# Last pass: output products split into two half-accumulations and rescheduled among the column builds and transposes, with matching changes to the scalar and vector engines

A Trainium2 kernel in raw Bass, reviewed for correctness before it was run.

## The reference

~~~python
import numpy as np
import jax
import jax.numpy as jnp
def _softmax(x, axis=-1):
    return jax.nn.softmax(x, axis=axis)
def _gelu(x):
    return jax.nn.gelu(x, approximate=True)
def _silu(x):
    return jax.nn.silu(x)
def _sigmoid(x):
    return jax.nn.sigmoid(x)
def _layernorm(x, axis=-1, eps=1e-05):
    m = jnp.mean(x, axis=axis, keepdims=True)
    v = jnp.var(x, axis=axis, keepdims=True)
    return (x - m) / jnp.sqrt(v + eps)
def _scatter_add(tgt, idx, src, axis=0):
    return tgt.at[idx].add(src)
def _segment_sum(src, seg, n):
    return jax.ops.segment_sum(src, seg, n)
kernel_name = 'mk_gnn_resnorm_d2_gnn_r32_1cd0ec'
def setup_inputs(seed: int=0):
    np.random.seed(seed)
    _w = jnp.asarray
    def _rec_inputs():
        import jax
        import jax.numpy as jnp
        _gk = jax.random.key(seed)
        x = -0.0003713 + 1 * jax.random.normal(jax.random.fold_in(_gk, 1), (3125, 128), jnp.float32)
        src = jax.random.randint(jax.random.fold_in(_gk, 2), (100000,), 0, 3125, jnp.int32)
        dst = jax.random.randint(jax.random.fold_in(_gk, 3), (100000,), 0, 3125, jnp.int32)
        _o = jnp.argsort(dst, stable=True)
        src = src[_o]
        dst = dst[_o]
        edge_weight = jax.random.uniform(jax.random.fold_in(_gk, 13), (100000,), jnp.float32, 0.0, 1)
        return (x, src, dst, edge_weight)
    x, src, dst, edge_weight = _rec_inputs()
    def _L0_gnn_setup():
        import jax, jax.numpy as jnp
        import numpy as np
        N_NODES = 3125
        N_EDGES = 20000
        D = 128
        L = 2
        def _layer_norm(h, g, b, eps=1e-05):
            mu = jnp.mean(h, axis=-1, keepdims=True)
            var = jnp.mean((h - mu) ** 2, axis=-1, keepdims=True)
            return (h - mu) * jax.lax.rsqrt(var + eps) * g + b
        key = jax.random.key(seed)
        ks = jax.random.split(key, 8)
        s = 1.0 / np.sqrt(D)
        return {'x': jax.random.normal(ks[0], (N_NODES, D), jnp.float32), 'edge_index': jax.random.randint(ks[1], (2, N_EDGES), 0, N_NODES, jnp.int32), 'Ws': jax.random.normal(ks[2], (L, D, D), jnp.float32) * s, 'bs': jax.random.normal(ks[3], (L, D), jnp.float32) * s, 'Wn': jax.random.normal(ks[4], (L, D, D), jnp.float32) * s, 'bn': jax.random.normal(ks[5], (L, D), jnp.float32) * s, 'Wa': jax.random.normal(ks[6], (L, 2 * D), jnp.float32) * s, 'ba': jax.random.normal(ks[7], (L,), jnp.float32) * s, 'gamma': jnp.ones((L, D), jnp.float32), 'beta': jnp.zeros((L, D), jnp.float32)}
    _L0_gnn_all = _L0_gnn_setup()
    _L0_gnn_in = {k: v for k, v in _L0_gnn_all.items() if k in ('Ws', 'bs', 'Wn', 'bn', 'Wa', 'ba', 'gamma', 'beta')}
    del _L0_gnn_all
    def _L1_gnn_setup():
        import jax, jax.numpy as jnp
        import numpy as np
        N = 3125
        E = 100000
        F_IN = 128
        C = 128
        key = jax.random.key(seed)
        k1, k2, k3, k4, k5, k6 = jax.random.split(key, 6)
        features = jax.random.normal(k1, (N, F_IN), dtype=jnp.float32)
        kernel = jax.random.normal(k2, (F_IN, C), dtype=jnp.float32) * (1.0 / np.sqrt(F_IN))
        bias = jax.random.normal(k3, (C,), dtype=jnp.float32) * 0.01
        edge_vals = jax.random.uniform(k4, (E,), dtype=jnp.float32)
        edge_row = jnp.sort(jax.random.randint(k5, (E,), 0, N, dtype=jnp.int32))
        edge_col = jax.random.randint(k6, (E,), 0, N, dtype=jnp.int32)
        return {'features': features, 'kernel': kernel, 'bias': bias, 'edge_vals': edge_vals, 'edge_row': edge_row, 'edge_col': edge_col}
    _L1_gnn_all = _L1_gnn_setup()
    _L1_gnn_in = {k: v for k, v in _L1_gnn_all.items() if k in ('kernel', 'bias')}
    del _L1_gnn_all
    return {'x': x, 'src': src, 'dst': dst, 'edge_weight': edge_weight, 'L0_gnn_Ws': _L0_gnn_in['Ws'], 'L0_gnn_bs': _L0_gnn_in['bs'], 'L0_gnn_Wn': _L0_gnn_in['Wn'], 'L0_gnn_bn': _L0_gnn_in['bn'], 'L0_gnn_Wa': _L0_gnn_in['Wa'], 'L0_gnn_ba': _L0_gnn_in['ba'], 'L0_gnn_gamma': _L0_gnn_in['gamma'], 'L0_gnn_beta': _L0_gnn_in['beta'], 'L1_gnn_kernel': _L1_gnn_in['kernel'], 'L1_gnn_bias': _L1_gnn_in['bias']}
def reference(x, src, dst, edge_weight, L0_gnn_Ws, L0_gnn_bs, L0_gnn_Wn, L0_gnn_bn, L0_gnn_Wa, L0_gnn_ba, L0_gnn_gamma, L0_gnn_beta, L1_gnn_kernel, L1_gnn_bias):
    import jax
    import jax.numpy as jnp
    def _L0_gnn_ref(x, edge_index, Ws, bs, Wn, bn, Wa, ba, gamma, beta):
        import jax, jax.numpy as jnp
        import numpy as np
        N_NODES = 3125
        N_EDGES = 20000
        D = 128
        L = 2
        def _layer_norm(h, g, b, eps=1e-05):
            mu = jnp.mean(h, axis=-1, keepdims=True)
            var = jnp.mean((h - mu) ** 2, axis=-1, keepdims=True)
            return (h - mu) * jax.lax.rsqrt(var + eps) * g + b
        num_nodes = x.shape[0]
        row, col = (edge_index[0], edge_index[1])
        for l in range(L):
            out_self = x @ Ws[l] + bs[l]
            neigh = x[row] @ Wn[l] + bn[l]
            logits = x[col] @ Wa[l, :D] + neigh @ Wa[l, D:] + ba[l]
            score = jax.nn.sigmoid(logits)[:, None]
            agg = jax.ops.segment_sum(neigh * score, col, num_segments=num_nodes)
            ssum = jax.ops.segment_sum(score, col, num_segments=num_nodes)
            h = jax.nn.gelu(out_self + agg / (ssum + 1e-06), approximate=False) + x
            x = _layer_norm(h, gamma[l], beta[l])
        return x
    def _L1_gnn_ref(features, kernel, bias, edge_vals, edge_row, edge_col):
        import jax, jax.numpy as jnp
        import numpy as np
        N = 3125
        E = 100000
        F_IN = 128
        C = 128
        h = features @ kernel
        msgs = edge_vals[:, None] * h[edge_col]
        out = jax.ops.segment_sum(msgs, edge_row, num_segments=features.shape[0])
        return jax.nn.relu(out + bias)
    edge_index = jnp.stack([src, dst])
    x = _layernorm(x + _L0_gnn_ref(x, edge_index, L0_gnn_Ws, L0_gnn_bs, L0_gnn_Wn, L0_gnn_bn, L0_gnn_Wa, L0_gnn_ba, L0_gnn_gamma, L0_gnn_beta), axis=-1)
    x = _layernorm(x + _L1_gnn_ref(x, L1_gnn_kernel, L1_gnn_bias, edge_weight, src, dst), axis=-1)
    return x
_drawn_inputs = setup_inputs
def setup_inputs(seed=0):
    import zlib
    import numpy as np
    out = dict(_drawn_inputs(seed))
    spreads = {'L0_gnn_gamma': (1.0, 0.2), 'L0_gnn_beta': (0.0, 0.1)}
    factors = {'L0_gnn_ba': 8.0, 'L1_gnn_bias': 8.0}
    for name, (base, spread) in spreads.items():
        noise = np.random.default_rng([zlib.crc32(name.encode()), seed]).standard_normal(out[name].shape)
        drawn = base * np.exp(spread * noise) if base else spread * noise
        out[name] = jnp.asarray(drawn.astype(out[name].dtype))
    for name, factor in factors.items():
        out[name] = (out[name] * factor).astype(out[name].dtype)
    return out
~~~

## The kernel before

This version passed the check below.

Parts that the change does not touch are left out, as marked.

~~~python
from contextlib import ExitStack
import concourse.bass as bass
from concourse import mybir
ALU = mybir.AluOpType
ACT = mybir.ActivationFunctionType
AX = mybir.AxisListType
F32 = mybir.dt.float32
F16 = mybir.dt.float16
BF16 = mybir.dt.bfloat16
I32 = mybir.dt.int32
U8 = mybir.dt.uint8
EPS_NORM = 1e-5
EPS_SCORE = 1e-6
ROUND = float(3 << 22)
def gnn_kernel(nc, x, src, dst, edge_weight, Ws, bs, Wn, bn, Wa, ba, gamma, beta, kernel1, bias1, out, all_edges=None):
    N, D = x.shape
    E = src.shape[0]
    L = Ws.shape[0]
    P = 125
    T = N // P
    K = E // P
    assert N == P * T and E == P * K and D == 128
    PASSES = L + 1
    all_edges = E if all_edges is None else all_edges
    PER_BANK = 4
    BANKFULS = -(-T // PER_BANK)
    NW = D + 2
    ONE, B = D, D + 1
    WIN = 2
    GW = 25
    GP = 26
    KEYS = WIN * T
    COLS = -(-N // (WIN * P))
    GROUPS = -(-N // (WIN * GW))
    SLOTS = 128
    HV = 128
    BLOCK = 32
    NBLK = E // BLOCK
    LASTB = (E - SLOTS) // BLOCK
    SPLIT = [(0, 10), (10, 20), (20, 25)]
    CW = COLS * P * WIN
    GC = GW * WIN
    JT = 5
    JC = JT * P
    READY = [-(-(j + 1) * JC // GC) for j in range(T // JT)]
    with ExitStack() as ctx:
        def sb(name, shape, dt=F32):
            return ctx.enter_context(nc.sbuf_tensor(name, shape, dt))
        def sem(name):
            return ctx.enter_context(nc.semaphore(name))
        ps = ctx.enter_context(nc.psum_tensor("ps", [128, 8, 512], F32))
# ... lines 52 to 87 left out
        NB = nb[0:P, 0:T * NW].rearrange("p (t d) -> p t d", d=NW)
        accT = xa[:, 0:N]
        KW = nb[:, 0:3 * KEYS * GP].bitcast(BF16).rearrange("q (s k j w) -> q s k j w", s=2, j=3, w=GP)
        tmp = ab[:].rearrange("p (t d) -> p t d", d=D)
        HI = hot[:, :, 0:HV, :]
        KEY = hot[:, :, HV:HV + KEYS, :]
# ... lines 94 to 96 left out
        S = [score_bufs[:, j * JC:(j + 1) * JC] for j in range(2)]
        PR = [score_bufs[:, 2 * JC:3 * JC], nb[0:P, T * NW:T * NW + JC]]
        flat = arena[:]
        class Carve:
            def __init__(self):
                self.at = 0
            def __call__(self, parts, n):
                self.at += n
                assert self.at <= 20352
                return flat[0:parts, self.at - n:self.at]
        cmp_ = flat[0:P, 0:T * COLS * P // 2 + 1].bitcast(BF16)[:, 0:T * COLS * P].rearrange("p (b w) -> p b w", b=T)
        cut = Carve()
# ... lines 109 to 111 left out
        C = flat[0:P, 0:-(-T * CW // 4)].bitcast(U8)[:, 0:T * CW].rearrange("p (r c) -> p r c", r=T)
        cut = Carve()
        W = [cut(P, T * 2 * P).rearrange("p (r c) -> p r c", r=T) for _ in range(2)]
# ... lines 115 to 140 left out
        COUNT_SPLIT = [(i * COLS * P // 4, (i + 1) * COLS * P // 4) for i in range(4)]
# ... lines 142 to 146 left out
        bidx = sb("bidx", [P, COLS], I32)
        assert NBLK == P * T
        node_table = nc.dram_tensor("node_table", [N, NW], F32).ap()
        h_table = nc.dram_tensor("h_table", [N, D], F32).ap()
        a_table = nc.dram_tensor("a_table", [N, 1], F32).ap()
        x1_table = nc.dram_tensor("x1_table", [N, D], F32).ap()
        blocks = nc.dram_tensor("edge_blocks", [LASTB + 1, 3 * SLOTS], I32).ap()
# ... lines 154 to 203 left out
        C_tev = sem("W_transposes_copied")
        C_o = sem("out_products_ready")
        C_add = sem("out_products_added")
        tab = sem("tables_written")
# ... lines 208 to 233 left out
        LOADS = 16 * (9 * L + 2)
        NJ = T // JT
        USES = [range(l * NJ, (l + 1) * NJ + (NJ if l == L - 1 else 0)) for l in range(L)]
        USES.append(range(USES[-1].stop, USES[-1].stop + BANKFULS))
        g_steps = [0]
        p_steps = [0]
# ... lines 240 to 242 left out
        RUN = 8
        MIX = {"vector": [0, 1, None, None], "tensor": [0, 1, 2, None, None], "scalar": [None, None, 0, 1, 2]}
        LEAD = 1
        assert GROUPS + LEAD <= 5 * COLS
        def steps_loop(eng, step, hook, mix=None, group=None, lead=0, peeled=()):
            for j in range(T // JT):
                G = READY[j] + lead
                hook(j, 0)
                extra = group is not None and j + 1 < T // JT and READY[j + 1] - READY[j] > RUN // 2 * 3
                if extra and mix[0] is not None:
                    whole(group, mix, G, G % 2)
                step(j * T, j, 0, (j * T) % 2, True)
                if extra and mix[0] is None:
                    whole(group, mix, G, G % 2)
                G += extra
# ... lines 258 to 269 left out
                                    m += 1
                                else:
                                    group(i * 2 + (G + u), (G + u) % 2, part)
                    body, count = (pair, RUN // 2) if group is None or j + 1 == T // JT else (mixed, RUN // 4)
                    start = 1 if h in peeled else 0
                    if start:
                        body(0)
                    with eng.Fori(start, count) as i:
                        body(i)
                    if body is mixed:
                        G += RUN // 2
                hook(j, 4)
        def whole(group, mix, G, slot):
            for part in mix:
                if part is not None:
                    group(G, slot, part)
        def first_groups(eng, group, mix, lead=0):
            first = READY[0] + lead
            with eng.Fori(0, first // 2) as i:
                whole(group, mix, i * 2, 0)
                whole(group, mix, i * 2 + 1, 1)
            for G in range(first // 2 * 2, first):
                whole(group, mix, G, G % 2)
        def WT(k, q):
            n = PER_BANK * P
            c0, c1 = q * n, min((q + 1) * n, T * P)
            if k < 3:
                return WT_flat[k][:, c0:c1]
            return WT_head[:, c0:c1] if q < 3 else score_bufs[:, c0 - 3 * n:c1 - 3 * n]
        LAST = COLS - 1
        LAST_C = LAST // 2
        LAST_G = GROUPS - 5 * LAST
        assert LAST % 2 == 0 and len(range(0, T, 2)) == COLS
        def columns_loop(eng, body):
            body(0, 0, "first")
            body(1, 0, "second")
            with eng.Fori(0, LAST_C - 1) as i:
                c = i + 1
                body(i * 2 + 2, c, "even")
                body(i * 2 + 3, c, "odd")
            body(LAST, LAST_C, "last")
        def behind_items(kind, ks=2):
            if kind == "first":
                return []
            items = []
            for q in range(BANKFULS):
                if kind == "odd" and q and q - 1 + EVEN_PRODUCTS < BANKFULS:
                    items.append(("product", q - 1 + EVEN_PRODUCTS))
                items += [("turn", q, k) for k in range(ks)]
                if kind == "even" and q % 2 and q // 2 < EVEN_PRODUCTS:
                    items.append(("product", q // 2))
                if kind == "last" and q:
                    items.append(("product", q - 1))
            if kind == "last":
                items.append(("product", BANKFULS - 1))
            return items
        EVEN_PRODUCTS = 3
        def groups_in(kind):
            return LAST_G if kind == "last" else 5
        def parity(kind):
            return 1 if kind in ("second", "odd") else 0
        def column_items(kind):
            builds = [("build", g, i) for g in range(groups_in(kind)) for i in range(3)]
            work, items, n = behind_items(kind), [], 0
            for m, b in enumerate(builds):
                items.append(b)
                upto = n if m % 3 != 1 else (m + 2) * len(work) // len(builds)
                items += work[n:upto]
                n = upto
            return items
        def products_in(kind, g):
            at, found = -1, []
            for item in column_items(kind):
                if item[0] == "build":
                    at = item[1]
                elif item[0] == "product" and at == g:
                    found.append(item[1])
            return found
        def span(q):
            return range(q * PER_BANK, min(T, (q + 1) * PER_BANK))
        FREE_A, FREE_AEV = 4, 3
        FREE_B = 2
        FREE_C, FREE_CEV, FREE_T, FREE_TEV, FREE_O, FREE_ADD = 4, 3, 14, 2, 7, 7
        NBU = -(-T // 3)
        U_ALL = NBU + 2 * BANKFULS
        def general_loads(sp, l):
            if l == 0:
                sp.wait_ge(A_ev, 3 * READY[0] + FREE_AEV)
                sp.dma_start(src_i, src.rearrange("(p k) -> p k", k=K)).then_inc(g_in, 16)
                sp.dma_start(dst_i, dst.rearrange("(p k) -> p k", k=K)).then_inc(g_in, 16)
                sp.dma_start(wgt, edge_weight.rearrange("(p k) -> p k", k=K)).then_inc(g_in, 16)
            if l < L:
                sp.wait_ge(nb_sb, (NBU + BANKFULS) * (l + 1))
                sp.dma_start(node_table.rearrange(hl, t=T), NB).then_inc(tab, 16)
                sp.wait_ge(a_sb, BANKFULS * (l + 1))
                sp.dma_start(a_table.rearrange("(o n) d -> o (n d)", o=1), ab[0:1, 0:N]).then_inc(tab, 16)
            else:
                sp.wait_ge(h_sb, BANKFULS)
                sp.dma_start(h_table.rearrange(tiles, p=P), so[:]).then_inc(tab, 16)
            sp.wait_ge(tab, 32 * (l + 1) if l < L else 32 * L + 16)
        @block.sync
        def _(sp):
            sp.dma_start(samp_i, dst.rearrange("(p b e) -> p b e", b=T, e=BLOCK)).then_inc(samp_in, 16)
            for f, a in enumerate((src, dst, edge_weight.bitcast(I32))):
                over = bass.AP(a.tensor, 0, [[BLOCK, LASTB + 1], [1, SLOTS]])
                sp.dma_start(blocks[:, f * SLOTS:(f + 1) * SLOTS], over).then_inc(blocks_out, 16)
            fast = is_fast(sp)
            for l in range(PASSES):
                with sp.If(fast == 0):
                    general_loads(sp, l)
                if l == L - 1:
                    sp.wait_ge(pre_gelu, l * T // JT)
                    sp.dma_start(x_in, x.rearrange(tiles, p=P)).then_inc(x0_in, 16)
                    sp.wait_ge(new_x, L * T // JT)
                    sp.dma_start(x1_table.rearrange(tiles, p=P), xs[:]).then_inc(x1_out, 16)
                    sp.wait_ge(x1_out, 16)
                    sp.dma_start(tmp, x1_table.rearrange(hl, t=T)).then_inc(x1_in, 16)
            for q in range(BANKFULS):
                t = span(q)
                sp.wait_ge(fin_ok, q + 1)
# ... lines 390 to 402 left out
        def pool_finish(pool, l):
# ... lines 404 to 414 left out
            for j in range(NJ - 1):
                y, u = of_group(xs, j), of_group(accum, j)
                pool.wait_ge(mean_ok, l * (NJ - 1) + j + 1)
                nc.gpsimd.tensor_tensor(u, u, of_group(so, j), ALU.add).then_inc(pre_gelu, 1)
                if l == L - 1 and j:
                    outer(j - 1)
                pool.wait_ge(gelu_ok, l * NJ + j + 1)
# ... lines 422 to 480 left out
            return nb[0:P, 0:T * NW].rearrange("p (t d) -> p t d", d=NW)[:, bass.ds(r, 1), c0:c1].rearrange("p o d -> p (o d)")
        def count_group_on(pe):
            def group(G, slot, i):
                w0, w1 = SPLIT[i]
                pe.wait_ge(A_hot, G + 1)
                pe.wait_ge(A_ev, G * 3 + (i + 1))
                for w in range(w0, w1):
                    last = pe.matmul(ps[:, 4 + i, (w - w0) * KEYS:(w - w0 + 1) * KEYS], HI[:, slot, :, w],
                                     KEY[:, slot, :, w], start=True, stop=True)
                last.then_inc(A_bank, 1)
            return group
        def attention_products(pe, l, group):
            pe.sem_inc(B_mm[l], FREE_B)
            def hook(j, h):
                if h == 0 and j >= 2:
                    pe.wait_ge(B_ev[l], j - 1)
            def step(n, j, r, slot, first):
                pe.wait_ge(B_p[l], n + 1 + FREE_B)
                for k in range(JT):
                    last = pe.matmul(ps[0:P, 2 * (j % 2) + k // 3, (k % 3) * (D + 1):(k % 3 + 1) * (D + 1)],
                                     PR[slot][:, k * P:(k + 1) * P], nb_row(r, 0, D + 1),
                                     start=(first and k % 3 == 0), stop=False, skip_group_check=True)
                last.then_inc(B_mm[l], 1)
            steps_loop(pe, step, hook, MIX["tensor"], group, LEAD)
        def last_products(pe):
            pe.sem_inc(C_bank, FREE_C)
            pe.sem_inc(C_t, FREE_T)
            pe.sem_inc(C_o, FREE_O)
            def build(G, slot, i):
                w0, w1 = SPLIT[i]
                pe.wait_ge(C_hot, G + 1)
                pe.wait_ge(C_ev, G * 3 + (i + 1))
                for w in range(w0, w1):
                    for j in range(3):
                        last = pe.matmul(ps[:, i, (w - w0) * KEYS:(w - w0 + 1) * KEYS], HI[:, slot, :, w],
                                         KW[:, slot, :, j, w], start=(j == 0), stop=(j == 2))
                last.then_inc(C_bank, 1)
            def turn(par, q, k, evacs, n, bank):
                pe.wait_ge(C_ev, evacs)
                pe.wait_ge(C_tev, n + 1)
                for r in span(q):
                    last = pe.transpose(ps[0:P, bank, (r % PER_BANK) * P:(r % PER_BANK + 1) * P],
                                        W[par][:, r, k * P:(k + 1) * P], ident[0:P, 0:P])
                last.then_inc(C_t, 1)
            def product(c, q, ks, turned):
                pe.wait_ge(C_tev, turned)
                if q == 0:
                    pe.wait_ge(C_h, c + 1)
                pe.wait_ge(C_add, c * 7 + (FREE_ADD + (q - 2 if q >= 3 else (0, -2, -1)[q])))
                n = len(span(q)) * P
                for k in range(ks):
                    last = pe.matmul(ps[:, 5 + q % 3, 0:n], hcur[:, k, :], WT(k, q), start=(k == 0), stop=(k == ks - 1))
                last.then_inc(C_o, 1)
            def column(s, c, kind):
                par = parity(kind)
                for item in column_items(kind):
                    if item[0] == "build":
                        g, i = item[1:]
                        build(s * 5 + g, (par + g) % 2, i)
                    elif item[0] == "turn":
                        q, k = item[1:]
                        turn(1 - par, q, k, s * 15 + FREE_CEV, (s - 1) * 14 + (2 * q + k), 3 + k)
                    else:
                        q = item[1]
                        product(c - 1, q, 4, (c - 1) * 28 + (14 + 2 * q + 2 + FREE_TEV))
            columns_loop(pe, column)
            for q in range(BANKFULS + 1):
                if q < BANKFULS:
                    turn(0, q, 0, LAST * 15 + 3 * LAST_G + FREE_CEV, LAST * 14 + q, 3 + q % 2)
                if q:
                    product(LAST_C, q - 1, 1, LAST * 14 + q + FREE_TEV)
            pe.wait_ge(C_add, 7 * (LAST_C + 1) + FREE_ADD)
            for q in range(BANKFULS):
                for r in span(q):
                    last = pe.transpose(ps[0:P, q, (r % PER_BANK) * D:(r % PER_BANK + 1) * D], accT[:, r * P:(r + 1) * P], ident[:])
                last.then_inc(C_back, 1)
        def general_products(pe, l):
            def chunk(k, first):
                pe.wait_ge(g_oh[l], k + 1)
                pe.wait_ge(g_msg[l], k + 2)
                for t in range(T):
                    last = pe.matmul(ps[0:P, t // PER_BANK, (t % PER_BANK) * D:(t % PER_BANK + 1) * D], onehot[:, t, :], msg,
                                     start=(first and t % PER_BANK == 0), stop=False, skip_group_check=True)
                if l < L:
                    last = pe.matmul(ps[0:P, 7, 0:T], oh_row, oh_s, start=first, stop=False, skip_group_check=True)
                last.then_inc(g_used[l], 1)
            pe.sem_inc(g_used[l], 1)
            chunk(0, True)
            with pe.Fori(1, K) as k:
                chunk(k, False)
        @block.tensor
        def _(pe):
            count_group = count_group_on(pe)
            pe.wait_ge(consts, 1)
            for b in range(T):
                pe.wait_ge(cmp_ok, b + 1)
                for i, (w0, w1) in enumerate(COUNT_SPLIT):
                    last = pe.matmul(ps[0:1, 4 + i, 0:w1 - w0], ones16[:], cmp_[:, b, w0:w1], start=(b == 0), stop=(b == T - 1))
            last.then_inc(row_ps, 1)
            def nodes(l):
                pe.wait_ge(x_in_s, 16)
                pe.wait_ge(consts, 2)
                if l:
                    pe.wait_ge(B_ev[l - 1], NJ)
                for q in range(BANKFULS):
                    if l == 0 and q == 4:
                        pe.wait_ge(row_sb, 2)
                        for c in range(COLS):
                            last = pe.matmul(ps[0:P, 7, c:c + 1], count_row[:, c * P:(c + 1) * P], ones[0:1, 0:1],
                                             start=True, stop=True)
                        last.then_inc(cnt_ok, 1)
                    if l:
                        pe.wait_ge(new_x, (l - 1) * NJ + span(q)[-1] // JT + 1)
                    for t in span(q):
                        last = pe.transpose(ps[:, q, (t % PER_BANK) * P:(t % PER_BANK + 1) * P], xs[:, t, :], ident[0:P, 0:P])
# ... lines 596 to 607 left out
                for u in range(U_ALL):
                    if u >= 7:
                        pe.wait_ge(nb_sb, (NBU + BANKFULS) * l + u - 6)
                    if u < NBU:
                        for r in range(3 * u, min(T, 3 * u + 3)):
                            last = pe.matmul(ps[0:P, u % 7, (r % 3) * NW:(r % 3 + 1) * NW], xT[:, r::T], wideN[:, l, :], start=True, stop=True)
                        last.then_inc(nb_ps, 1)
                    elif u < NBU + BANKFULS:
                        for t in span(u - NBU):
                            last = pe.matmul(ps[0:P, u % 7, (t % PER_BANK) * D:(t % PER_BANK + 1) * D], xT[:, t * P:(t + 1) * P],
# ... lines 618 to 627 left out
            for u in range(10):
                a, half = u // 2, u % 2
                pe.wait_ge(prep_ok[a], 1)
                if u >= 7:
                    pe.wait_ge(et_sb, u - 6)
                cs = range(8) if half == 0 else range(8, COLS)
                for j, c in enumerate(cs):
                    last = pe.transpose(ps[:, u % 7, :].bitcast(BF16)[:, j * 128:j * 128 + P], e_16[a][:, c, :], ident16[0:P, 0:P])
# ... lines 636 to 661 left out
            nc.scalar.activation(u, u, ACT.Gelu).then_inc(gelu_ok, 1)
        def count_copies_on(act):
            def group(G, slot, i):
                w0, w1 = SPLIT[i]
                act.wait_ge(A_bank, G * 3 + (i + 1 + FREE_A))
                n = (w1 - w0) * WIN
                nc.scalar.copy(C[:, :, bass.ds(G * GC + WIN * w0, n)] if not isinstance(G, int) else
                               C[:, :, G * GC + WIN * w0:G * GC + WIN * w0 + n],
                               ps[0:P, 4 + i, 0:n * T].rearrange("p (c r) -> p r c", r=T)).then_inc(A_ev, 1)
            return group
        def attention_scores(act, l, group):
            def hook(j, h):
                if h == 2 and j:
                    gelu(act, l, j - 1)
            def step(n, j, r, slot, first):
                act.wait_ge(B_p[l], n + 1)
                nc.scalar.activation(S[slot], ab[:, j * JC:(j + 1) * JC], ACT.Sigmoid, bias=nb_row(r, B, B + 1)).then_inc(B_s[l], 1)
            act.wait_ge(nb_sb, (NBU + BANKFULS) * (l + 1))
            act.wait_ge(a_sb, BANKFULS * (l + 1))
            steps_loop(act, step, hook, MIX["scalar"], group, peeled=(1,))
            gelu(act, l, NJ - 1)
        def last_copies(act):
            act.sem_inc(C_ev, FREE_CEV)
            act.sem_inc(C_tev, FREE_TEV)
            act.wait_ge(new_x, L * NJ)
            act.wait_ge(h_sb, BANKFULS)
            act.wait_ge(x1_out, 16)
            def build(G, g, par, i):
                w0, w1 = SPLIT[i]
                act.wait_ge(C_bank, G * 3 + (i + 1 + FREE_C))
                n = (w1 - w0) * WIN
                c0 = g * GC + WIN * w0
                nc.scalar.copy(W[par][:, :, c0:c0 + n], ps[0:P, i, 0:n * T].rearrange("p (c r) -> p r c", r=T)).then_inc(C_ev, 1)
            def turn(c, q, k, n, bank):
                act.wait_ge(C_t, n + (1 + FREE_T))
                act.wait_ge(C_o, c * 7 + (q + 1))
                m = len(span(q))
                nc.scalar.copy(WT(k % 4, q), ps[0:P, bank, 0:m * P]).then_inc(C_tev, 1)
            def rows_of_h(c, ks):
                act.wait_ge(C_o, c * 7 + FREE_O)
                h = so[:, bass.ds(c * 4, ks), :] if not isinstance(c, int) else so[:, 4 * c:4 * c + ks, :]
                nc.scalar.copy(hcur[:, 0:ks, :], h).then_inc(C_h, 1)
            def column(s, c, kind):
                par = parity(kind)
                if kind in ("even", "last"):
                    rows_of_h(c - 1, 4)
                if kind != "first":
                    act.wait_ge(C_t, s * 14)
                for item in column_items(kind):
                    if item[0] == "build":
                        g, i = item[1:]
                        build(s * 5 + g, g, par, i)
                    elif item[0] == "turn":
                        q, k = item[1:]
                        turn(c if par else c - 1, q, k if par else k + 2, (s - 1) * 14 + (2 * q + k), 3 + k)
            columns_loop(act, column)
            for q in range(BANKFULS):
                turn(LAST_C, q, 0, LAST * 14 + q, 3 + q % 2)
                if q == 0:
                    rows_of_h(LAST_C, 1)
        @block.scalar
        def _(act):
            act.dma_start(xs[:], x.rearrange(tiles, p=P)).then_inc(x_in_s, 16)
            for l in range(L):
                act.dma_start(wideN[:, l, 0:D], Wn[l]).then_inc(w_in, 16)
                act.dma_start(wideS[:, l, :], Ws[l]).then_inc(w_in, 16)
                act.dma_start(wa1[:, l:l + 1], Wa[l, 0:D].unsqueeze(1)).then_inc(w_in, 16)
                act.dma_start(wa2[:, l, :], Wa[l, D:2 * D].partition_broadcast(D)).then_inc(w_in, 16)
                act.dma_start(biasN[:, l, 0:D], bn[l].partition_broadcast(P)).then_inc(w_in, 16)
                act.dma_start(biasS[:, l, :], bs[l].partition_broadcast(P)).then_inc(w_in, 16)
                act.dma_start(ba_b[:, l:l + 1], ba[l:l + 1].partition_broadcast(P)).then_inc(w_in, 16)
                act.dma_start(gam[:, l, :], gamma[l].partition_broadcast(P)).then_inc(w_in, 16)
                act.dma_start(bet[:, l, :], beta[l].partition_broadcast(P)).then_inc(w_in, 16)
            act.dma_start(kern[:], kernel1).then_inc(w_in, 16)
            act.dma_start(bi1[:], bias1.partition_broadcast(P)).then_inc(w_in, 16)
            def nodes(l):
                for q in range(1, BANKFULS, 2):
                    n = len(span(q)) * P
                    act.wait_ge(xt_ps, l * BANKFULS + q + 1)
                    nc.scalar.copy(xT[:, q * PER_BANK * P:q * PER_BANK * P + n], ps[:, q, 0:n]).then_inc(xt_sa, 1)
                if l == L:
                    for q in range(BANKFULS):
                        t = span(q)
                        act.wait_ge(nb_ps, (NBU + BANKFULS) * L + q + 1)
                        nc.scalar.copy(so[:, t.start:t.stop, :], ps[0:P, q, 0:len(t) * D].rearrange("p (t d) -> p t d", d=D)).then_inc(h_sb, 1)
                    return
                act.wait_ge(w_in, LOADS)
                act.wait_ge(cmp_ok, T)
                for q in range(BANKFULS):
                    n = len(span(q)) * P
                    act.wait_ge(a_ps, l * BANKFULS + q + 1)
                    nc.scalar.activation(ab[:, q * PER_BANK * P:q * PER_BANK * P + n], ps[0:P, (q + NBU + BANKFULS) % 7, 0:n], ACT.Identity,
                                         bias=ba_b[:, l:l + 1]).then_inc(a_sb, 1)
            act.wait_ge(row_ps, 1)
            for i in (2, 3):
                w0, w1 = COUNT_SPLIT[i]
                last = nc.scalar.copy(count_row[:, w0:w1], ps[0:1, 4 + i, 0:w1 - w0])
            last.then_inc(row_sb, 1)
            nodes(0)
# ... lines 761 to 772 left out
            for u in range(10):
                if u == 4:
                    act.wait_ge(rest_ok, 2)
                    nc.scalar.copy(e_16[4], e_f[5]).then_inc(prep_ok[4], 1)
                a, half = u // 2, u % 2
                c0, c1 = (0, 8) if half == 0 else (8, COLS)
                act.wait_ge(et_ps, u + 1)
                nc.scalar.copy(edgesT[:, a, c0 * 5 * GP:c1 * 5 * GP].rearrange("q (c g w) -> q c g w", g=5, w=GP)[:, :, :, 0:GW],
# ... lines 781 to 865 left out
        def attention_weights(dve, l, link, group):
            dve.sem_inc(B_p[l], FREE_B)
            def pool_statistics(j, second):
                n = 2 if l == L - 1 else 1
                dve.wait_ge(res_ok, l * (NJ - 1) + n * j + second + 1)
                if n == 1 and j >= 2:
                    dve.wait_ge(new_x, j - 1)
                if second and j >= 1:
                    dve.wait_ge(new_x, l * NJ + j)
                statistics(dve, link, of_group(xs, j), use_of(l, j, second), JT)
            def mean(j):
                dve.wait_ge(B_mm[l], (j + 1) * T + FREE_B)
                parts = []
                for b, t, n in ((2 * (j % 2), j * JT, 3), (2 * (j % 2) + 1, j * JT + 3, 2)):
                    v = ps[0:P, b, 0:n * (D + 1)].rearrange("p (t d) -> p t d", d=D + 1)
                    parts.append((v[:, :, 0:D], v[:, :, D], t, n))
                finish_mean(dve, link, l, j, parts, B_ev[l], by_pool=j < NJ - 1)
            def hook(j, h):
                if h == 0 and group is not None:
                    dve.wait_ge(A_ev, 3 * READY[j] + FREE_AEV)
                if h == 1 and j:
                    mean(j - 1)
                    if l == L - 1 and j > 1:
                        pool_statistics(j - 2, 1)
                if h == 3 and j:
                    pool_statistics(j - 1, 0)
            def step(n, j, r, slot, first):
                dve.wait_ge(B_s[l], n + 1)
                dve.wait_ge(B_mm[l], n + 1)
                c = C[:, r, j * JC:(j + 1) * JC] if isinstance(r, int) else C[:, bass.ds(r, 1), j * JC:(j + 1) * JC].rearrange("p o c -> p (o c)")
                nc.vector.tensor_tensor(PR[slot], S[slot], c, ALU.mult).then_inc(B_p[l], 1)
            steps_loop(dve, step, hook, MIX["vector"], group, LEAD)
            mean(NJ - 1)
            if l == L - 1:
                pool_statistics(NJ - 2, 1)
            if l < L - 1:
                dve.wait_ge(new_x, l * NJ + NJ - 2)
            finish_residual(dve, link, l, NJ - 1)
            if l == L - 1:
                dve.wait_ge(new_x, l * NJ + NJ - 1)
            finish_norm(dve, link, l, NJ - 1)
            finish_outer(dve, l, NJ - 1)
        def last_onehots(dve):
            dve.sem_inc(C_add, FREE_ADD)
            def build(G, slot):
                dve.wait_ge(C_bank, G * 3 + 1)
                nc.vector.tensor_tensor(KEY[:, slot], gathered(1, G).to_broadcast([128, KEYS, GP]), iota_rep[:, 0:KEYS, :],
                                        ALU.is_equal).then_inc(C_key, 1)
                nc.vector.tensor_tensor(HI[:, slot], gathered(0, G).to_broadcast([128, HV, GP]), iota_rep[:], ALU.is_equal)
                dve.wait_ge(C_key, G + 1)
                nc.vector.tensor_tensor(KW[:, slot], KEY[:, slot].unsqueeze(2).to_broadcast([128, KEYS, 3, GP]),
                                        (edgesT[:, 2:5, G * GP:(G + 1) * GP] if isinstance(G, int) else edgesT[:, 2:5, bass.ds(G * GP, GP)]).unsqueeze(1).to_broadcast([128, KEYS, 3, GP]),
                                        ALU.mult).then_inc(C_hot, 1)
            def add(c, q):
                n = len(span(q)) * P
                part = accT[:, q * PER_BANK * P:q * PER_BANK * P + n]
                dve.wait_ge(C_o, c * 7 + (q + 1 + FREE_O))
                dve.wait_ge(C_add, c * 7 + (q + 1))
                nc.vector.tensor_tensor(part, part, ps[:, 5 + q % 3, 0:n], ALU.add).then_inc(C_add, 1)
            def column(s, c, kind):
                for g in range(groups_in(kind)):
                    build(s * 5 + g, (parity(kind) + g) % 2)
                    if g:
                        for q in products_in(kind, g - 1):
                            add(c - 1, q)
                    elif kind == "odd":
                        for q in products_in("even", 4):
                            add(c - 1, q)
                    elif kind == "last":
                        for q in products_in("odd", 4):
                            add(c - 2, q)
                    elif kind == "even":
                        assert not products_in("odd", 4)
            columns_loop(dve, column)
            for q in products_in("last", LAST_G - 1):
                add(LAST_C - 1, q)
            for q in range(BANKFULS):
                add(LAST_C, q)
        def general_sums(dve, l):
            def link(ins):
                ins.then_inc(g_chain, 1)
                g_steps[0] += 1
                dve.wait_ge(g_chain, g_steps[0])
            if l == 0:
                dve.wait_ge(g_in, 48)
                for ids, parts, m in ((src_i, src_hl, T), (dst_i, dst_tl, P)):
                    link(nc.vector.tensor_copy(parts[:, 1, :], ids))
                    link(nc.vector.tensor_scalar(parts[:, 0, :], parts[:, 1, :], -(m - 1) / 2, 1.0 / m, ALU.add, ALU.mult))
                    link(nc.vector.tensor_scalar(parts[:, 0, :], parts[:, 0, :], ROUND, -ROUND, ALU.add, ALU.add))
                    link(nc.vector.scalar_tensor_tensor(parts[:, 1, :], parts[:, 0, :], -float(m), parts[:, 1, :], ALU.mult, ALU.add))
            dve.sem_inc(g_msg[l], 1)
            g_i = src_i if l < L else dst_i
            row, blk = (dst_tl[:, 1, :], dst_tl[:, 0, :]) if l < L else (src_hl[:, 0, :], src_hl[:, 1, :])
            with dve.Fori(0, K) as k:
                nc.vector.tensor_copy(gidx, g_i[:, bass.ds(k, 1)]).then_inc(g_idx[l], 1)
                nc.vector.tensor_copy(aidx, dst_i[:, bass.ds(k, 1)]).then_inc(g_idx[l], 1)
                dve.wait_ge(g_used[l], k + 1)
                nc.vector.tensor_scalar(oh_row, iota_f[0:P, 0:P], row[:, bass.ds(k, 1)], None, ALU.is_equal).then_inc(g_hot[l], 1)
                nc.vector.tensor_scalar(oh_blk, iota_f[0:P, 0:T], blk[:, bass.ds(k, 1)], None, ALU.is_equal).then_inc(g_hot[l], 1)
                dve.wait_ge(g_hot[l], k * 2 + 2)
                nc.vector.tensor_tensor(onehot, oh_row.unsqueeze(1).to_broadcast([P, T, P]), oh_blk.unsqueeze(2).to_broadcast([P, T, P]),
                                        ALU.mult).then_inc(g_oh[l], 1)
                if l < L:
                    dve.wait_ge(g_score[l], k + 1)
                    nc.vector.tensor_scalar(oh_s, oh_blk, score, None, ALU.mult)
                    nc.vector.tensor_scalar(msg, rows[:, 0:D], score, None, ALU.mult).then_inc(g_msg[l], 1)
                else:
                    dve.wait_ge(g_rows[l], k * 16 + 16)
                    nc.vector.tensor_scalar(msg, rows[:, 0:D], wgt[:, bass.ds(k, 1)], None, ALU.mult).then_inc(g_msg[l], 1)
            dve.wait_ge(g_used[l], K + 1)
            if l == L:
                dve.sem_inc(C_back, BANKFULS)
                return
            for q in range(BANKFULS):
                t = span(q)
                nc.vector.tensor_copy(accum[:, t.start:t.stop, :], ps[0:P, q, 0:len(t) * D].rearrange("p (t d) -> p t d", d=D))
            link(nc.vector.tensor_copy(general_scores, ps[0:P, 7, 0:T]))
# ... lines 983 to 988 left out
        def _(dve):
# ... lines 990 to 1015 left out
            link(nc.vector.tensor_scalar(bidx_f[:], ps[0:P, 7, 0:COLS], -1.0, 0.0, ALU.add, ALU.max))
            nc.vector.tensor_scalar(bidx[:], bidx_f[:], float(LASTB), None, ALU.min).then_inc(bidx_ok, 1)
            dve.wait_ge(w_in, LOADS)
            for l in range(L):
# ... lines 1020 to 1025 left out
            def nodes(l):
# ... lines 1027 to 1032 left out
                for u in range(NBU):
                    n = min(3, T - 3 * u)
                    dve.wait_ge(nb_ps, l * (NBU + BANKFULS) + u + 1)
                    nc.vector.tensor_tensor(NB[:, 3 * u:3 * u + n, :], ps[0:P, u % 7, 0:n * NW].rearrange("p (t d) -> p t d", d=NW),
# ... lines 1037 to 1094 left out
_INS = ['x', 'src', 'dst', 'edge_weight', 'L0_gnn_Ws', 'L0_gnn_bs', 'L0_gnn_Wn', 'L0_gnn_bn', 'L0_gnn_Wa', 'L0_gnn_ba',
        'L0_gnn_gamma', 'L0_gnn_beta', 'L1_gnn_kernel', 'L1_gnn_bias']
def kernel(**inputs):
# ... lines 1098 to 1103 left out
    for name in _INS:
        a = _np.ascontiguousarray(inputs[name])
        arrays[f"in_{name}_dram"] = a
        args.append(nc.dram_tensor(f"in_{name}_dram", a.shape, _mybir.dt.from_np(a.dtype), kind="ExternalInput").ap())
    out = nc.dram_tensor("out_dram", (3125, 128), _mybir.dt.float32, kind="ExternalOutput").ap()
# ... lines 1109 to 1112 left out
~~~

## The change

The output product of a column pair used to run as one block of four matmuls, and could start only after all four transposed slices had been copied. It now runs as two halves of two matmuls, so that half 0 needs only the even column's slices. The halves are spread more evenly between the transposes of the even and odd columns, to keep TensorE evenly loaded. The copy of h rows moves next to the first transpose, and VectorE's adds follow the new places of the finishing halves.

~~~diff
--- before.py
+++ after.py
@@ -310,19 +310,22 @@
             body(LAST, LAST_C, "last")
         def behind_items(kind, ks=2):
             if kind == "first":
                 return []
-            items = []
+            items, halves = [], []
+            if kind in ("even", "odd"):
+                qs = range(EVEN_PRODUCTS) if kind == "even" else range(EVEN_PRODUCTS, BANKFULS)
+                halves = [("product", q, half) for q in qs for half in range(2)]
             for q in range(BANKFULS):
-                if kind == "odd" and q and q - 1 + EVEN_PRODUCTS < BANKFULS:
-                    items.append(("product", q - 1 + EVEN_PRODUCTS))
+                if kind == "odd":
+                    items += [halves.pop(0)] + (halves if q == BANKFULS - 1 else [])
                 items += [("turn", q, k) for k in range(ks)]
-                if kind == "even" and q % 2 and q // 2 < EVEN_PRODUCTS:
-                    items.append(("product", q // 2))
+                if kind == "even" and halves:
+                    items.append(halves.pop(0))
                 if kind == "last" and q:
-                    items.append(("product", q - 1))
+                    items += [("product", q - 1, 0), ("product", q - 1, 1)]
             if kind == "last":
-                items.append(("product", BANKFULS - 1))
+                items += [("product", BANKFULS - 1, 0), ("product", BANKFULS - 1, 1)]
             return items
         EVEN_PRODUCTS = 3
         def groups_in(kind):
             return LAST_G if kind == "last" else 5
@@ -341,9 +344,9 @@
             at, found = -1, []
             for item in column_items(kind):
                 if item[0] == "build":
                     at = item[1]
-                elif item[0] == "product" and at == g:
+                elif item[0] == "product" and item[2] and at == g:
                     found.append(item[1])
             return found
         def span(q):
             return range(q * PER_BANK, min(T, (q + 1) * PER_BANK))
@@ -521,17 +524,18 @@
                 for r in span(q):
                     last = pe.transpose(ps[0:P, bank, (r % PER_BANK) * P:(r % PER_BANK + 1) * P],
                                         W[par][:, r, k * P:(k + 1) * P], ident[0:P, 0:P])
                 last.then_inc(C_t, 1)
-            def product(c, q, ks, turned):
+            def product(c, q, half, ks, turned):
                 pe.wait_ge(C_tev, turned)
                 if q == 0:
                     pe.wait_ge(C_h, c + 1)
                 pe.wait_ge(C_add, c * 7 + (FREE_ADD + (q - 2 if q >= 3 else (0, -2, -1)[q])))
                 n = len(span(q)) * P
-                for k in range(ks):
+                for k in range(2 * half, min(ks, 2 * half + 2)):
                     last = pe.matmul(ps[:, 5 + q % 3, 0:n], hcur[:, k, :], WT(k, q), start=(k == 0), stop=(k == ks - 1))
-                last.then_inc(C_o, 1)
+                if k == ks - 1:
+                    last.then_inc(C_o, 1)
             def column(s, c, kind):
                 par = parity(kind)
                 for item in column_items(kind):
                     if item[0] == "build":
@@ -540,16 +544,16 @@
                     elif item[0] == "turn":
                         q, k = item[1:]
                         turn(1 - par, q, k, s * 15 + FREE_CEV, (s - 1) * 14 + (2 * q + k), 3 + k)
                     else:
-                        q = item[1]
-                        product(c - 1, q, 4, (c - 1) * 28 + (14 + 2 * q + 2 + FREE_TEV))
+                        q, half = item[1:]
+                        product(c - 1, q, half, 4, (c - 1) * 28 + (14 * half + 2 * q + 2 + FREE_TEV))
             columns_loop(pe, column)
             for q in range(BANKFULS + 1):
                 if q < BANKFULS:
                     turn(0, q, 0, LAST * 15 + 3 * LAST_G + FREE_CEV, LAST * 14 + q, 3 + q % 2)
                 if q:
-                    product(LAST_C, q - 1, 1, LAST * 14 + q + FREE_TEV)
+                    product(LAST_C, q - 1, 0, 1, LAST * 14 + q + FREE_TEV)
             pe.wait_ge(C_add, 7 * (LAST_C + 1) + FREE_ADD)
             for q in range(BANKFULS):
                 for r in span(q):
                     last = pe.transpose(ps[0:P, q, (r % PER_BANK) * D:(r % PER_BANK + 1) * D], accT[:, r * P:(r + 1) * P], ident[:])
@@ -702,18 +706,18 @@
                 h = so[:, bass.ds(c * 4, ks), :] if not isinstance(c, int) else so[:, 4 * c:4 * c + ks, :]
                 nc.scalar.copy(hcur[:, 0:ks, :], h).then_inc(C_h, 1)
             def column(s, c, kind):
                 par = parity(kind)
-                if kind in ("even", "last"):
-                    rows_of_h(c - 1, 4)
                 if kind != "first":
                     act.wait_ge(C_t, s * 14)
                 for item in column_items(kind):
                     if item[0] == "build":
                         g, i = item[1:]
                         build(s * 5 + g, g, par, i)
                     elif item[0] == "turn":
                         q, k = item[1:]
+                        if q == k == 0 and not par:
+                            rows_of_h(c - 1, 4)
                         turn(c if par else c - 1, q, k if par else k + 2, (s - 1) * 14 + (2 * q + k), 3 + k)
             columns_loop(act, column)
             for q in range(BANKFULS):
                 turn(LAST_C, q, 0, LAST * 14 + q, 3 + q % 2)
@@ -934,9 +938,10 @@
                     elif kind == "last":
                         for q in products_in("odd", 4):
                             add(c - 2, q)
                     elif kind == "even":
-                        assert not products_in("odd", 4)
+                        for q in products_in("odd", 4):
+                            add(c - 2, q)
             columns_loop(dve, column)
             for q in products_in("last", LAST_G - 1):
                 add(LAST_C - 1, q)
             for q in range(BANKFULS):
~~~

## The check

The check is the build for the chip, then a run in the instruction-level simulator with its race detector on. The run must end, and the outputs must be finite and agree with the reference within bounds. The ways it can end:

A. it passes
B. a data race: two accesses to the same memory (SBUF, PSUM or DRAM) that nothing orders, a PSUM bank conflict among them
C. a semaphore race: a wait that different increments can meet, or an increment or clear that is not ordered with a wait and can change what the wait sees
D. deadlock or hang: instructions wait on each other for ever, whether the build finds the cycle, the simulator stops, or the run times out
E. NaN or inf turns up in an output or on the way
F. wrong values: finite, but they differ from the reference by more than the check allows
G. a read of memory that was never written or still holds another tile's data, or an access out of bounds
H. the build refuses the kernel: no space, an operand or instruction that the hardware rules do not allow, or a check of the builder such as low-precision accumulation
I. the chip stops the program with an error

## The review, before the run

Sizes: COLS = 13, LAST = 12, LAST_C = 6, LAST_G = 3, BANKFULS = 7. `columns_loop` runs "first" (s=0), "second" (s=1), then `Fori(0, 5)` with c = i+1 for "even" s=2..10 and "odd" s=3..11, then "last" (s=12, c=6).

**Schedules.**
- "even" has 20 work items, cut at 4, 8, 12, 16, 20. Half 1 of products 0, 1, 2 falls in groups 1, 2, 4.
- "odd" has 22 items, cut at 4, 8, 13, 17, 22. Half 1 of products 3, 4, 5, 6 falls in groups 0, 2, 3, 4.
- "last" gives [0], [1, 2, 3], [4, 5, 6].

**Halves in PSUM: safe.** `start=(k == 0)` is in half 0 and `stop=(k == ks - 1)` in half 1. Banks 5–7 belong to products only; builds use 0–2 and turns 3–4. Halves of different q never interleave. `if k == ks - 1` gives one C_o increment per product, also for ks=1.

**C_tev thresholds: safe.** `(c - 1) * 28 + (14 * half + 2 * q + 2 + FREE_TEV)` counts column 2(c-1) for half 0 and column 2c-1 for half 1.

**WT reuse: safe.** An odd turn q overwrites WT(0..1, q) after `act.wait_ge(C_o, c * 7 + (q + 1))`. Half 1 of product q precedes turn q on TensorE for every q, 5 and 6 included.

**hcur: safe.** `rows_of_h(c - 1, 4)` still waits for all of pair c-2. Product 0 comes after turn (0,0), so `pe.wait_ge(C_h, c + 1)` can be met. "first" has no turns, so the condition `not par` selects the same columns as before.

**Deadlock: none found.** Product 0 of a pair waits for add 6 of the pair before. That add follows only the even column's first build, which needs groups up to G-2.

**VectorE's adds: the place that deserves the least trust.** Product 6 now ends in group 4 of "odd", so its add moves into the next column. The old guard `assert not products_in("odd", 4)` became `for q in products_in("odd", 4): add(c - 2, q)`. That list is [6], and it is emitted in the Fori body, so it runs on every trip.

At i=0 the column is s=2 and c=1. The column before it is "second", which has no products, so the call is `add(-1, 6)`.
- Its wait on C_o is -7 + 6 + 1 + 7 = 7, which `pe.sem_inc(C_o, FREE_O)` already meets.
- Its wait on C_add is 0.

The instruction therefore runs. It reads `ps[:, 5, 0:125]`, adds what an earlier stage left there into accT columns 3000–3124, and increments C_add.

Nothing orders that read before product (pair 0, q=0, half 0), which writes bank 5 in the same column. That product waits for C_add ≥ 7, and the initial credit alone meets it. Its earlier wait `pe.wait_ge(C_hot, G + 1)` with G=10 is met by the build before the spurious add. The C_tev and C_h waits come from ScalarE and carry no later VectorE progress. VectorE's read and TensorE's write of bank 5 are unordered.

The extra increment also leaves C_add one ahead for good. Product 3 of pair 0 waits for 8, meant to be add(0,0), and the spurious add supplies it. The bank-reuse wait is one add too weak from there on. The final `pe.wait_ge(C_add, 7 * (LAST_C + 1) + FREE_ADD)` needs 56 of 57, so the closing transposes may read accT before add(6,6) lands.

If no race were reported, the values would still be wrong, because stale sums enter the last node tile. Bank 5 was written by the earlier node stages over all 128 partitions (`ps[:, q, ...]`), so a read of unwritten memory or a NaN is unlikely. C_add is incremented by VectorE alone, so a semaphore race is not the natural report.

The adds on later trips and in "last" have the right pair: new c-2 equals old c-1, and add(4,6) is correct.

Chances: A 4%, B 81%, C 3%, D 2%, E 1%, F 6%, G 1%, H 2%, I 0%.

Forecast: B

## The result

The version failed with a data race.

~~~text
PsumBankConflict: PSUM bank conflict (core 0): PE WRITE(ps) and the earlier DVE READ(ps) both use PSUM bank 5, partitions 0-31, and nothing orders them: the earlier instruction is DVE instruction #757 and engine PE is only synchronized with DVE instructions through #756. Two engines may not access one 2048-byte PSUM bank within the same 32-partition quadrant at the same time, reads included and whether or not their bytes overlap (here partitions 0-127 on DVE and 0-127 on PE): the bank is one single-ported RAM per partition and the hardware does not arbitrate. On trn2 the NEFF runs to completion and NRT reports TRAINIUM_NC_ERROR_TYPE_PSUM_COLLISION (NRT_EXEC_COMPLETED_WITH_ERR, code 1004), a colliding read can return corrupted data and a colliding Activation or DVE write is mostly dropped; measured for every pairing of a PE write, an Activation read or write and a DVE read or write in one block, clean across quadrants and across banks. Order the two with a semaphore wait, or put them on different banks. (neuron-cc's scheduler fences such pairs, in a pass concourse does not run; Tile serializes the accesses to each PSUM bank.)
Prior Instruction I-12451 : DVE TensorTensor wait:S[out_products_added]>=R[DVE_tmp_12448] out=[dt.float32@xa_set+3000:[[3200, 128], [1, 125]]] in=[dt.float32@xa_set+3000:[[3200, 128], [1, 125]], dt.float32@ps_set+2560:[[4096, 128], [1, 125]]] op=AluOpType.add  update:S[out_products_added]++1
Current Instruction I-5063 :  PE Matmult wait:S[out_products_added]>=R[PE_tmp_5060] out=[dt.float32@ps_set+2560:[[4096, 128], [1, 500]]] in=[dt.float32@arena_set+12500:[[20352, 125], [1, 500]], dt.float32@hcur_set:[[512, 125], [1, 128]]] start_tensor_calc=True stop_tensor_calc=False tile_size=(128, 128) tile_position=(0, 0) 
~~~

## The repair

A later version passed the same check. Against the failing version:

~~~diff
--- before.py
+++ after.py
@@ -297,22 +297,24 @@
                 return WT_flat[k][:, c0:c1]
             return WT_head[:, c0:c1] if q < 3 else score_bufs[:, c0 - 3 * n:c1 - 3 * n]
         LAST = COLS - 1
         LAST_C = LAST // 2
         LAST_G = GROUPS - 5 * LAST
         assert LAST % 2 == 0 and len(range(0, T, 2)) == COLS
         def columns_loop(eng, body):
             body(0, 0, "first")
             body(1, 0, "second")
-            with eng.Fori(0, LAST_C - 1) as i:
-                c = i + 1
-                body(i * 2 + 2, c, "even")
-                body(i * 2 + 3, c, "odd")
+            body(2, 1, "even")
+            body(3, 1, "odd")
+            with eng.Fori(0, LAST_C - 2) as i:
+                c = i + 2
+                body(i * 2 + 4, c, "even")
+                body(i * 2 + 5, c, "odd")
             body(LAST, LAST_C, "last")
         def behind_items(kind, ks=2):
             if kind == "first":
                 return []
             items, halves = [], []
             if kind in ("even", "odd"):
                 qs = range(EVEN_PRODUCTS) if kind == "even" else range(EVEN_PRODUCTS, BANKFULS)
                 halves = [("product", q, half) for q in qs for half in range(2)]
             for q in range(BANKFULS):
@@ -932,19 +934,19 @@
                     if g:
                         for q in products_in(kind, g - 1):
                             add(c - 1, q)
                     elif kind == "odd":
                         for q in products_in("even", 4):
                             add(c - 1, q)
                     elif kind == "last":
                         for q in products_in("odd", 4):
                             add(c - 2, q)
-                    elif kind == "even":
+                    elif kind == "even" and not (isinstance(c, int) and c == 1):
                         for q in products_in("odd", 4):
                             add(c - 2, q)
             columns_loop(dve, column)
             for q in products_in("last", LAST_G - 1):
                 add(LAST_C - 1, q)
             for q in range(BANKFULS):
                 add(LAST_C, q)
         def general_sums(dve, l):
             def link(ins):
~~~

## Which parts matter

Each of these was run through the same check:

- only the part of the repair at lines 306 to 309 (from `with eng.Fori(0, LAST_C - 1) as i:`) of the failing version: failed with a data race, as before
- only the part of the repair at lines 941 to 941 (from `elif kind == "even":`) of the failing version: failed with a data race, as before

## Why

The cause is the "even" branch of `column` in `last_onehots`. The old `assert not products_in("odd", 4)` became `for q in products_in("odd", 4): add(c - 2, q)`.

**Why the list is no longer empty.** "odd" now has 22 work items, cut at 4, 8, 13, 17 and 22. Items 19 and 20 are the two halves of product 6, so product 6 finishes in group 4. Its add is therefore carried into the next column, after that column's first build.

**Why the first trip is wrong.** The loop body runs for c = 1 to 5. For c = 2 and later, the "odd" column before it did finish product 6 of pair c-2. For c = 1 the column before is "second", which issues no products. The body still emits `add(-1, 6)`.

Its two waits are -7 + 6 + 1 + 7 = 7 on C_o and -7 + 6 + 1 = 0 on C_add. The free credits meet the first and the second asks for nothing, so nothing stops it.

**How this gives the message.** The add's operands match the prior instruction: `xa_set+3000`, 125 columns, with `ps_set+2560`. Since 2560 / 512 = 5, that is bank 5, as `5 + q % 3` gives for q = 6.

The current instruction is a matmul into bank 5 with 500 columns, start true and stop false. That is half 0 of product 0 or 3. The operand at arena column 12500 begins right where the two 6250-column `W` buffers end. It fits slice 0, q = 0, although the carving of the WT buffers is left out.

On TensorE in column s = 2, that half comes after `build(10, …, 0)` and `build(10, …, 1)`, both behind `pe.wait_ge(C_hot, G + 1)` with G = 10. The 11th C_hot increment is the KW multiply of build 10. The stray add is VectorE's next instruction.

The product's own wait is C_add ≥ 7, which `dve.sem_inc(C_add, FREE_ADD)` meets. So TensorE is ordered after the instruction before the add and not after the add itself: #756 against #757.

The stray increment also leaves C_add one too high from then on.

**The repair.** The peel turns the c = 1 columns into calls with a Python integer. The guard `not (isinstance(c, int) and c == 1)` then skips the add there. The runs of the parts show that both are needed:
- With the peel alone, `body(2, 1, "even")` still emits `add(-1, 6)`.
- With the guard alone, c is the loop expression `i + 1`, `isinstance(c, int)` is false, and the add is emitted as before.

Together they cure the fault; they do not just hide it. The stray read, the stray addition and the extra increment all disappear. C_add ends at 7 + 7 × 7 = 56, the value of the final wait. Product 0 of pair 1 waits for 14, and only `add(0, 6)` supplies the 14th.

The split halves, the new item order, the C_tev thresholds and the moved `rows_of_h` are unchanged in the passing version, so they are not at fault.

**Not settled.** The message does not name the trip. On the next trip the surplus increment would let product 0 pass after `add(0, 5)`, with the same gap of one instruction before `add(0, 6)`. Column s = 2 is inferred because it meets the hazard first. How far the values would have been off was not run.

## On a chip

Yes. By the code, the add on the first trip runs whatever the timing, so it adds whatever bank 5 holds at that moment into `accT` columns 3000–3124, and the surplus C_add increment weakens the later bank-reuse waits. If the read and the matmul overlap in time, the Trainium skill's "PSUM — Partial Sum Buffer" says the hardware does not arbitrate: it raises a collision error and the reader mostly gets wrong data; whether they would overlap on a chip is not shown.

## The review in hindsight

The review found the fault and the right letter. What decided it was placing product 6 by the cut numbers, seeing that its add moves into the next column, and then evaluating the new branch at the first trip: "so the call is `add(-1, 6)`". It checked that both waits were already met, and showed that neither C_hot nor C_add orders TensorE after the add. The tool's bank, operands and missing order agree with this.

It also saw the surplus C_add increment, and the count of 56 in the repaired code fits that reading. Its remarks on wrong values and on the closing transposes rest on counting alone, since no run shows them. No step of the review is contradicted by the runs.

## What to carry to other kernels

When rescheduling carries work from one trip into the next, evaluate the carried call at the first trip with real numbers. A negative pair index can pass every wait on free credits and run as a stray instruction. An assert replaced by a loop over the list it required to be empty marks a case that has become live, so check every entry into that branch. A guard that tests whether a loop-derived index is a Python integer cannot single out one trip of a runtime loop: here the peel and the guard each failed alone and passed only together.
